# A change to a kernel

A Trainium2 kernel in raw Bass. Each change is traced through the code before it is run; then its result is given, and at the end why.

## The inputs

From the reference program:

~~~python
kernel_name = 'mk_adj_preln_d1_adj_r2_12b02e'
~~~

The reference program's inputs, by name, type and shape:

~~~text
x: float32 [8, 1024, 256]
adj: float32 [8, 1024, 1024]
L0_gnn_W1: float32 [512, 256]
L0_gnn_b1: float32 [512]
L0_gnn_gamma: float32 [512]
L0_gnn_beta: float32 [512]
L0_gnn_W2: float32 [256, 512]
L0_gnn_b2: float32 [256]
~~~

## The kernel

This version passes the check below. Parts that the changes do not touch are left out, as marked.

~~~python
from contextlib import ExitStack
import concourse.bass as bass
from concourse import mybir
ALU = mybir.AluOpType
ACT = mybir.ActivationFunctionType
RMAX = bass.bass_isa.ReduceOp.max
F32 = mybir.dt.float32
F16 = mybir.dt.float16
BF16 = mybir.dt.bfloat16
U32 = mybir.dt.uint32
P = 128
BANK = 512
HI, LO = 0, 1
H0_SCALE = 2.0 ** 8
PT_SCALE = 2.0 ** -7
W_SCALE = 2.0 ** 8
ZN_SCALE = 2.0 ** 4
XW_SCALE = 2.0 ** -7
BIAS_ROOM = 2.0 ** -8
TINY = 2.0 ** -100
LEAST = 2.0 ** -126
EXPONENT = 0x7F800000
EPS = 1e-5
class Batch:
    def __init__(self, loop, offset):
        self.loop, self.offset, self.slot = loop, offset, offset % 2
    def next(self, k):
        return Batch(self.loop, self.offset + k)
    def index(self):
        return self.loop + self.offset
    def count(self, per_batch, more):
        return self.loop * per_batch + (self.offset * per_batch + more)
def wait_reuse(eng, sem, value):
    if not (isinstance(value, int) and value <= 0):
        eng.wait_ge(sem, value)
def hypergraph_block(nc, x, adj, first_weights, w1t, b1, gamma, beta, w2t, b2, out):
    N, C, DIN = x.shape
    DH = w1t.shape[1]
    DOUT = w2t.shape[1]
    T = C // P
    DT = DIN // P
    HT_ = DH // P
    assert C == 1024 and T == 8 and DIN == DOUT == 256 and DH == BANK and N % 2 == 0 and N >= 4
    ONE = DIN
    LO_AT = DIN + 8
    HL = LO_AT + DIN
    GROUPS = 4
    GT = T // GROUPS
    QUARTERS = 4
    QT = T // QUARTERS
    X_STEPS, Z_STEPS, N_STEPS = 11, 11, 5
    EARLY_DEGREES = (3, 5)
    Z_BEHIND = 2
    ZRING = 6
    RING = 8
    BIAS_BANK, DEGREE_BANK = 7, 6
    WPARTS = 3
    CT_FIRST = 6
    PER_BATCH = 5 * T + 4
    with ExitStack() as ctx:
        def sb(name, shape, dt=F32):
            return ctx.enter_context(nc.sbuf_tensor(name, shape, dt))
        def sem(name):
            return ctx.enter_context(nc.semaphore(name))
        adj_in = sb("adj_in", [P, T, C])
        inc = sb("incidence", [P, 2, T, C], BF16)
        inc_t = sb("incidence_t", [P, 2, T, T, P], BF16)
        x_in = sb("x_in", [P, T, DIN])
        u = sb("h0_ring", [P, 2, GT, DIN])
        h0 = sb("h0_split", [P, T, HL], F16)
        res = sb("residual", [P, 2, T, DOUT])
        edge = sb("edge_means", [P, T, 2, DIN], F16)
        pt = sb("pt_split", [P, DT, 2, C], F16)
        z = sb("z", [P, T, DH])
        zt = z[:, :, :].bitcast(F16).rearrange("p t (k c) -> p t k c", c=P)
        zs = sb("z_split_ring", [P, ZRING, 2, DH], F16)
        xw = sb("xw_split", [P, T, 2, DOUT], F16)
        xf = sb("xw_ring", [P, 2, DOUT])
        w1s = sb("w1_split", [P, DT, 2, DH], F16)
        w2s = sb("w2_split", [P, HT_, 2, DOUT], F16)
        b1_row = sb("b1_row", [P, DH])
        b2_row = sb("b2_row", [P, DOUT])
        bw_row = sb("bias_w2_row", [P, DOUT])
        edge_w = sb("edge_weights", [P, C])
        junk = sb("junk", [P, C])
# ... lines 86 to 93 left out
        be = sb("edge_inverse", [P, 2, T])
        gb = sb("gamma_beta", [P, 2, HT_])
        w_col = sb("first_weight_columns", [P, WPARTS, T])
        w_part = sb("first_weight_parts", [P, T, WPARTS], BF16)
# ... lines 98 to 102 left out
        spare = xw[:, :, :, :].rearrange("p t s o -> p (t s o)").bitcast(F32)
        w2f = spare[:, 0:HT_ * DOUT].rearrange("p (h o) -> p h o", o=DOUT)
        gf = spare[:, HT_ * DOUT:2 * HT_ * DOUT].rearrange("p (h o) -> p h o", o=DOUT)
        beta_cols = zs[:, 0:2, :, :].rearrange("p r s h -> p (r s h)").bitcast(F32)[:, 0:HT_ * P].rearrange("p (t m) -> p t m", m=P)
        acc_ring = ctx.enter_context(nc.psum_tensor("acc", [P, RING, BANK], F32))
        def place(stage, b, i):
            first = isinstance(b.loop, int) and b.offset == 0
            opening = isinstance(b.loop, int) and b.offset < 2
            last = isinstance(b.loop, int) and b.offset == N - 1
            k = b.offset
            if stage == "A":
                at = (0, 2 * T + 4)[k] if opening else 8 * T + PER_BATCH * (k - 2)
            elif stage == "B":
                at = T if first else 4 * T + 4 + PER_BATCH * (k - 1)
            elif stage == "C":
                at = T + 4 if first else 6 * T + PER_BATCH * (k - 1)
            elif stage == "D":
                at = 3 * T + 4 + PER_BATCH * k - (T if last else 0)
            elif stage == "E":
                at = 5 * T + PER_BATCH * k - (T + 4 if last else 0)
            else:
                at = 7 * T + PER_BATCH * k - (2 * T + 4 if last else 0)
            return (at + i) % RING
        def bank(stage, b, i):
            return acc_ring[:, place(stage, b, i), :]
        def u_tile(b, t):
            return res[:, b.slot, t, :] if b.offset < 2 else u[:, t // GT % 2, t % GT, :]
        def u_group(b, g):
            return res[:, b.slot, GT * g:GT * (g + 1), :] if b.offset < 2 else u[:, g % 2, :, :]
        def counts(b, half):
            at = place("A", b, T // 2 * half)
            return acc_ring[:, at:at + T // 2, ONE]
        x_loaded = sem("x_loaded")
        w_loaded = sem("w_loaded")
        adj_loaded = [sem(f"adj_loaded{q}") for q in range(QUARTERS)]
        x_first = sem("x_first")
        weights_loaded = sem("weights_loaded")
        w1_loaded = sem("w1_loaded")
        rows_loaded = sem("rows_loaded")
        stored = [sem(f"stored{q}") for q in range(QUARTERS)]
        ones_set = sem("ones_set")
        max_here = sem("max_here")
        max_all = sem("max_all")
        bias_step = sem("bias_step")
        w1_scale = sem("w1_scale")
        w2_scale = sem("w2_scale")
        x_half = sem("x_half")
        z_half = sem("z_half")
        col_loaded = sem("col_loaded")
        col_step = sem("col_step")
        first_degree = sem("first_degree")
        deg_read = sem("deg_read")
        b2_loaded = sem("b2_loaded")
        res_base = sem("res_base")
        w2_loaded = sem("w2_loaded")
        beta_ready = sem("beta_ready")
        gamma_w2 = sem("gamma_w2")
        bias_done = sem("bias_done")
        bias_read = sem("bias_read")
        w_hi = sem("w_hi")
        w_ready = sem("w_ready")
# ... lines 164 to 198 left out
        def rows(ap, b):
            if isinstance(b.loop, int):
                part = ap[b.offset:b.offset + 1]
            else:
                part = ap[bass.ds(b.index(), 1)]
            return part.rearrange("b (p t) d -> p (b t) d", t=T)
        block = ctx.enter_context(nc.Block())
        @block.sync
        def _(sp):
            def load_x(b):
                if 1 <= b.offset <= 2:
                    sp.wait_ge(x_added, b.count(T, 0))
                else:
                    wait_reuse(sp, res_ready, b.count(T, 0))
                sp.dma_start(x_in[:, :, :], rows(x, b)).then_inc(x_loaded, 16)
            def load_adj(b, q):
                wait_reuse(sp, inc_ready, b.count(T, QT * (q + 1) - T))
                sp.dma_start(adj_in[:, QT * q:QT * (q + 1), :],
                             rows(adj, b)[:, QT * q:QT * (q + 1), :]).then_inc(adj_loaded[q], 16)
            def load_edge_weights(b):
                if b.offset > 1:
                    sp.wait_ge(deg_done, b.count(T, 0))
                if isinstance(b.loop, int):
                    first = adj[b.offset:b.offset + 1, 0, :]
                else:
                    first = adj[bass.ds(b.index(), 1), 0, :]
                sp.dma_start(edge_w[:, :], first.to_broadcast([P, C])).then_inc(w_loaded, 16)
            def transpose_inc(b, q):
                ts = slice(QT * q, QT * (q + 1))
                sp.dma_start_transpose(inc_t[:, b.slot, ts, :, :].rearrange("p a k c -> p (a k) c"),
                                       inc[:, b.slot, ts, :].rearrange("p a e -> p (a e)"))\
                    .then_inc(inc_t_ready[q], 16)
            def transpose_z(b, q):
                slot = QT * q % ZRING
                sp.dma_start_transpose(zt[:, QT * q:QT * (q + 1), :, :].rearrange("p a k c -> p (a k) c"),
                                       zs[:, slot:slot + QT, :, :].rearrange("p a b h -> p (a b h)"))\
                    .then_inc(zt_ready[q], 16)
            def store(b, q):
                ts = slice(QT * q, QT * (q + 1))
                sp.dma_start(rows(out, b)[:, ts, :], res[:, b.slot, ts, :]).then_inc(stored[q], 16)
            def step(b, load=True, turn_h=True, turn_z=True):
                if turn_h:
                    load_edge_weights(b.next(2))
                for q in range(QUARTERS):
                    if turn_z:
                        sp.wait_ge(zs_ready, b.count(T, T + QT * (q + 1)))
                    if turn_h and q == QUARTERS - 1:
                        sp.wait_ge(inc_ready, b.count(QUARTERS, 3 * QUARTERS) * QT)
                    if turn_z and not turn_h:
                        transpose_z(b.next(1), q)
                        continue
                    sp.wait_ge(out_ready, b.count(QUARTERS, q + 1) * QT)
                    store(b, q)
                    if turn_z:
                        transpose_z(b.next(1), q)
                if turn_z and not turn_h:
                    for q in range(QUARTERS):
                        sp.wait_ge(out_ready, b.count(QUARTERS, q + 1) * QT)
                        store(b, q)
                if turn_h:
                    for q in range(QUARTERS):
                        transpose_inc(b.next(2), q)
                if load:
                    load_x(b.next(3))
                    for q in range(QUARTERS):
                        load_adj(b.next(3), q)
            b0, nxt = Batch(0, 0), Batch(0, 1)
            x_rows = rows(x, b0)
            sp.dma_start(x_in[:, 0:T // 2, :], x_rows[:, 0:T // 2, :]).then_inc(x_first, 16)
            sp.dma_start(x_in[:, T // 2:T, :], x_rows[:, T // 2:T, :]).then_inc(x_loaded, 16)
            for q in range(QUARTERS):
                load_adj(b0, q)
            sp.dma_start(gb[:, 1, :], beta).then_inc(weights_loaded, 16)
            sp.dma_start(gb[:, 0, :], gamma).then_inc(weights_loaded, 16)
            sp.dma_start(w_col[:, 0, :], first_weights).then_inc(col_loaded, 16)
            sp.dma_start(w1f, w1t.rearrange("(t p) h -> p t h", p=P)).then_inc(w1_loaded, 16)
            sp.dma_start(w2f, w2t.rearrange("(t p) o -> p t o", p=P)).then_inc(w2_loaded, 16)
            sp.dma_start(b2_row[:, :], b2.to_broadcast([P, DOUT])).then_inc(b2_loaded, 16)
            for q in range(2):
                sp.wait_ge(inc_ready, QT * (q + 1))
                transpose_inc(b0, q)
            load_x(nxt)
            for q in range(2, QUARTERS):
                sp.wait_ge(inc_ready, QT * (q + 1))
                transpose_inc(b0, q)
            for q in range(QUARTERS):
                load_adj(nxt, q)
            sp.dma_start(b1_row[:, :], b1.to_broadcast([P, DH])).then_inc(rows_loaded, 16)
            load_edge_weights(nxt)
            for q in range(QUARTERS - 1):
                sp.wait_ge(inc_ready, T + QT * (q + 1))
                transpose_inc(nxt, q)
            sp.wait_ge(inc_ready, 2 * T)
            transpose_inc(nxt, QUARTERS - 1)
            for q in range(QUARTERS):
                sp.wait_ge(zs_ready, QT * (q + 1))
                transpose_z(b0, q)
            load_x(Batch(0, 2))
            for q in range(QUARTERS):
                load_adj(Batch(0, 2), q)
            for n in range(N - 3):
                step(Batch(0, n))
            step(Batch(0, N - 3), load=False)
            step(Batch(0, N - 2), load=False, turn_h=False)
            step(Batch(0, N - 1), load=False, turn_h=False, turn_z=False)
            for q in range(QUARTERS):
                sp.wait_ge(stored[q], 16 * N)
        @block.gpsimd
        def _(pool):
            nc.gpsimd.memset(h0[:, :, ONE:ONE + 1], 1.0).then_inc(ones_set, 1)
            def add_h0(b):
                for t in range(T):
                    pool.wait_ge(u_ready, b.count(T, t + 1))
                    nc.gpsimd.tensor_tensor(x_in[:, t, :], x_in[:, t, :], u_tile(b, t), ALU.add).then_inc(x_added, 1)
                pool.wait_ge(x_added, b.count(T, T))
            def add_b2(b):
                for t in range(T):
                    if t % QT == 0:
                        wait_reuse(pool, stored[t // QT], b.count(16, -16))
                    nc.gpsimd.tensor_tensor(res[:, b.slot, t, :], x_in[:, t, :], b2_row[:, :],
                                            ALU.add).then_inc(res_ready, 1)
            pool.wait_ge(weights_loaded, 32)
            for ht in range(HT_):
                last = nc.gpsimd.tensor_copy(beta_cols[:, ht, :], gb[:, 1, ht:ht + 1].to_broadcast([P, P]))
            last.then_inc(beta_ready, 1)
            pool.wait_ge(max_here, 1)
            nc.gpsimd.partition_all_reduce(wall[:, 0:2], wm[:, 0:2], P, RMAX).then_inc(max_all, 1)
            pool.wait_ge(w_hi, 1)
            pool.wait_ge(x_step, 2 * X_STEPS)
            nc.gpsimd.tensor_tensor(w1s[:, :, LO, :], w1f, w1s[:, :, HI, :], ALU.subtract).then_inc(w_ready, 1)
            pool.wait_ge(c_drained, T // 2)
            for t in range(T):
                nc.gpsimd.tensor_tensor(res[:, 1, t, :], x_in[:, t, :], res[:, 1, t, :], ALU.add).then_inc(x_added, 1)
            pool.wait_ge(w_hi, 2)
            nc.gpsimd.tensor_tensor(w2s[:, :, LO, :], gf, w2s[:, :, HI, :], ALU.subtract).then_inc(w_ready, 1)
            pool.wait_ge(x_added, 2 * T)
            add_h0(Batch(0, 2))
            pool.wait_ge(b2_loaded, 16)
            for slot in range(2):
                for t in range(T):
                    nc.gpsimd.tensor_tensor(res[:, slot, t, :], res[:, slot, t, :], b2_row[:, :],
                                            ALU.add).then_inc(res_ready, 1)
            add_b2(Batch(0, 2))
            for n in range(1, N - 2):
                add_h0(Batch(0, n + 2))
                add_b2(Batch(0, n + 2))
        @block.tensor
        def _(pe):
            def first_stage_a():
                b = Batch(0, 0)
                order = [(ct, et) for ct in range(CT_FIRST) for et in range(T)]
                order += [(ct, et) for et in range(T) for ct in range(CT_FIRST, T)]
                pe.wait_ge(ones_set, 1)
                for ct, et in order:
                    if et == 0:
                        pe.wait_ge(inc_ready, ct + 1)
                        pe.wait_ge(h0_ready, ct // GT + 1)
                    acc = bank("A", b, et)
                    cols = slice(P * et, P * (et + 1))
                    nc.tensor.matmul(acc[:, 0:ONE + 1], inc[:, b.slot, ct, cols], h0[:, ct, 0:ONE + 1],
                                     start=(ct == 0), stop=False)
                    last = nc.tensor.matmul(acc[:, 0:DIN], inc[:, b.slot, ct, cols], h0[:, ct, LO_AT:HL],
                                            start=False, stop=(ct == T - 1))
                    if ct == T - 1:
                        last.then_inc(a_done, 1)
            def bias_times_w2():
                pe.wait_ge(beta_ready, 1)
                pe.wait_ge(w2_loaded, 16)
                for ht in range(HT_):
                    last = nc.tensor.matmul(acc_ring[:, BIAS_BANK, 0:DOUT], beta_cols[:, ht, :], w2f[:, ht, :],
                                            start=(ht == 0), stop=(ht == HT_ - 1))
                last.then_inc(bias_done, 1)
            def first_degrees():
                pe.wait_ge(col_step, 5)
                for ct in range(T):
                    for et in range(T):
                        last = nc.tensor.matmul(acc_ring[:, DEGREE_BANK, WPARTS * ct:WPARTS * (ct + 1)],
                                                inc_t[:, 0, ct, et, :], w_part[:, et, :],
                                                start=(et == 0), stop=(et == T - 1))
                last.then_inc(first_degree, 1)
            def first_stage_b():
                b = Batch(0, 0)
                for half in range(2):
                    if half == 1:
                        bias_times_w2()
                    for q in (2 * half, 2 * half + 1):
                        pe.wait_ge(inc_t_ready[q], 16)
                    if half == 1:
                        first_degrees()
                    for et in range(T):
                        if half == 0:
                            pe.wait_ge(t1_ready, max(et + 1, 2))
                        for dt in range(DT):
                            acc = bank("B", b, 2 * half + dt)
                            for part in (HI, LO):
                                last = nc.tensor.matmul(acc[:, :], edge[:, et, part, P * dt:P * (dt + 1)],
                                                        inc_t[:, b.slot, 4 * half:4 * (half + 1), et, :],
                                                        start=(et == 0 and part == HI), stop=(et == T - 1 and part == LO))
                            if et == T - 1:
                                last.then_inc(b_done, 1)
            def stage_a(b):
                opening = isinstance(b.loop, int) and b.offset < 2
                pe.wait_ge(inc_ready, b.count(T, T))
                pe.wait_ge(h0_ready, b.count(GROUPS, GROUPS))
                for et in range(T):
                    if opening:
                        pe.wait_ge(c_drained, et + 1)
                    else:
# ... lines 407 to 409 left out
                    for ct in range(T):
                        nc.tensor.matmul(acc[:, 0:ONE + 1], inc[:, b.slot, ct, cols], h0[:, ct, 0:ONE + 1],
                                         start=(ct == 0), stop=False)
                        last = nc.tensor.matmul(acc[:, 0:DIN], inc[:, b.slot, ct, cols], h0[:, ct, LO_AT:HL],
                                                start=False, stop=(ct == T - 1))
                    last.then_inc(a_done, 1)
            def stage_b(b):
                for j in range(4):
                    dt, half = j % 2, j // 2
                    if dt == 0:
                        for q in (2 * half, 2 * half + 1):
                            pe.wait_ge(inc_t_ready[q], b.count(16, 16))
                    if not (isinstance(b.loop, int) and b.offset == 0):
                        pe.wait_ge(xf_ready, b.next(-1).count(T, j + 1))
                    acc = bank("B", b, j)
                    for et in range(T):
                        if j == 0:
                            pe.wait_ge(t1_ready, b.count(T, et + 1))
                        for part in (HI, LO):
                            last = nc.tensor.matmul(acc[:, :], edge[:, et, part, P * dt:P * (dt + 1)],
                                                    inc_t[:, b.slot, 4 * half:4 * (half + 1), et, :],
                                                    start=(et == 0 and part == HI), stop=(et == T - 1 and part == LO))
                    last.then_inc(b_done, 1)
            def stage_c(b):
                if isinstance(b.loop, int) and b.offset == 0:
                    pe.wait_ge(w_ready, 1)
                for t in range(T):
                    pe.wait_ge(pt_ready, b.count(4, 2 * (t // 4 + 1)))
                    if isinstance(b.loop, int) and b.offset == 0 and place("C", b, t) == DEGREE_BANK:
                        pe.wait_ge(deg_read, 1)
                    if isinstance(b.loop, int) and b.offset == 0 and place("C", b, t) == BIAS_BANK:
                        pe.wait_ge(bias_read, 1)
                    if not (isinstance(b.loop, int) and b.offset == 0):
                        pe.wait_ge(t2_ready, b.next(-1).count(T, t + 1))
                    acc = bank("C", b, t)
                    k = 0
                    for dt in range(DT):
                        for left, right in ((HI, HI), (HI, LO), (LO, HI)):
                            last = nc.tensor.matmul(acc[:, :], pt[:, dt, left, P * t:P * (t + 1)],
                                                    w1s[:, dt, right, :], start=(k == 0), stop=(k == 3 * DT - 1))
                            k += 1
                    last.then_inc(c_done, 1)
            def stage_d(b):
                final = isinstance(b.loop, int) and b.offset == N - 1
                if isinstance(b.loop, int) and b.offset == 0:
                    pe.wait_ge(w_ready, 2)
                for t in range(T):
                    if final:
                        pe.wait_ge(out_ready, b.next(-1).count(T, t + 1))
                    else:
                        pe.wait_ge(t1_ready, b.next(1).count(T, t + 1))
                    acc = bank("D", b, t)
                    if t % QT == 0:
                        pe.wait_ge(zt_ready[t // QT], b.count(16, 16))
                    k = 0
                    for ht in range(HT_):
                        for left, right in ((HI, HI), (HI, LO), (LO, HI)):
                            last = nc.tensor.matmul(acc[:, 0:DOUT], zt[:, t, HT_ * left + ht, :],
                                                    w2s[:, ht, right, :], start=(k == 0), stop=(k == 3 * HT_ - 1))
                            k += 1
                    last.then_inc(d_done, 1)
            def stage_e(b):
                final = isinstance(b.loop, int) and b.offset == N - 1
                for et in range(T):
                    if final:
# ... lines 475 to 480 left out
                    for ct in range(T):
                        if et == 0:
                            pe.wait_ge(xw_ready, b.count(T, ct + 1))
                        for part in (HI, LO):
                            last = nc.tensor.matmul(acc[:, 0:DOUT], inc[:, b.slot, ct, P * et:P * (et + 1)],
                                                    xw[:, ct, part, :],
                                                    start=(ct == 0 and part == HI), stop=(ct == T - 1 and part == LO))
                    last.then_inc(e_done, 1)
            def stage_f(b):
                final = isinstance(b.loop, int) and b.offset == N - 1
                for ct in range(T):
                    if final:
                        pe.wait_ge(t2_ready, b.count(T, ct + 1))
                    else:
                        pe.wait_ge(c_drained, b.next(1).count(T, ct + 1))
                    acc = bank("F", b, ct)
                    for et in range(T):
                        if ct == 0:
                            pe.wait_ge(t2_ready, b.count(T, et + 1))
                        for part in (HI, LO):
                            last = nc.tensor.matmul(acc[:, 0:DOUT], inc_t[:, b.slot, ct, et, :],
                                                    edge[:, et, part, :],
                                                    start=(et == 0 and part == HI), stop=(et == T - 1 and part == LO))
                    last.then_inc(f_done, 1)
            first_stage_a()
            first_stage_b()
            stage_c(Batch(0, 0))
            stage_a(Batch(0, 1))
            for n in range(N - 2):
                stage_d(Batch(0, n))
                stage_b(Batch(0, n + 1))
                stage_e(Batch(0, n))
                stage_c(Batch(0, n + 1))
                stage_f(Batch(0, n))
                stage_a(Batch(0, n + 2))
            stage_d(Batch(0, N - 2))
            stage_b(Batch(0, N - 1))
            stage_e(Batch(0, N - 2))
            stage_c(Batch(0, N - 1))
            stage_f(Batch(0, N - 2))
            stage_d(Batch(0, N - 1))
            stage_e(Batch(0, N - 1))
            stage_f(Batch(0, N - 1))
        @block.scalar
        def _(act):
            def copy(o, i, **kw):
                return nc.scalar.activation(o, i, ACT.Copy, **kw)
            def root_x(b):
                act.wait_ge(x_step, b.count(X_STEPS, 4))
                nc.scalar.activation(x_ln[:, 1, :], x_ln[:, 0, :], ACT.Sqrt).then_inc(x_step, 1)
            def h0_tiles(b, g):
                if g == 0:
                    act.wait_ge(x_step, b.count(X_STEPS, X_STEPS))
                relu_tiles(b, g)
            def relu_tiles(b, g):
                if b.offset > 1:
                    act.wait_ge(x_added, b.count(T, GT * (g - 1)))
                    act.wait_ge(h0_ready, b.count(GROUPS, g - 1))
                for i in range(GT):
                    t = GT * g + i
                    nc.scalar.activation(u_tile(b, t), x_in[:, t, :], ACT.Relu, scale=x_ln[:, 4, t:t + 1],
                                         bias=x_ln[:, 6, t:t + 1]).then_inc(u_ready, 1)
            def h0_hi_part(b, g):
                act.wait_ge(u_ready, b.count(T, GT * (g + 1)))
                if g == 0:
                    wait_reuse(act, a_done, b.count(T, 0))
                copy(h0[:, GT * g:GT * (g + 1), 0:DIN], u_group(b, g), scale=H0_SCALE).then_inc(h0_hi, 1)
            def z_split(b, t):
                if t == 0 and b.offset == 0:
                    act.wait_ge(z_half, Z_STEPS)
                elif t == (T // 2 if b.offset == 0 else 0):
# ... lines 552 to 560 left out
            def drain_b(b, j):
                act.wait_ge(b_done, b.count(4, j + 1))
                if j == 0:
                    wait_reuse(act, c_done, b.count(T, 0))
                dt, half = j % 2, j // 2
                copy(pt[:, dt, HI, BANK * half:BANK * (half + 1)], bank("B", b, j), scale=PT_SCALE).then_inc(pt_hi, 1)
            def phase_b(b, bx):
                drain_b(b, 0)
# ... lines 569 to 583 left out
            def z_relu_tile(b, t):
                act.wait_ge(c_drained, b.count(T, t + 1))
                nc.scalar.activation(z[:, t, :], z[:, t, :], ACT.Relu).then_inc(z_relu, 1)
            def root_z(b):
                act.wait_ge(z_step, b.count(Z_STEPS, 4))
                nc.scalar.activation(z_ln[:, 1, :], z_ln[:, 0, :], ACT.Sqrt).then_inc(z_step, 1)
            def phase_c(b):
                for t in range(T):
                    z_relu_tile(b, t)
                root_z(b)
                for t in range(T):
                    z_split(b, t)
            def phase_d(b):
                for t in range(T):
                    act.wait_ge(xf_ready, b.count(T, t + 1))
                    copy(xw[:, t, HI, :], xf[:, t % 2, :]).then_inc(xw_hi, 1)
            def phase_e(b):
                if isinstance(b.loop, int) and b.offset == N - 1:
                    act.wait_ge(f_done, b.count(T, 0))
                else:
                    act.wait_ge(b_done, b.count(4, 8))
                for et in range(T):
                    act.wait_ge(e_done, b.count(T, et + 1))
                    copy(edge[:, et, HI, :], bank("E", b, et)[:, 0:DOUT], scale=be[:, b.slot, et:et + 1]).then_inc(t2_hi, 1)
            def t1_hi_part(b, et):
                act.wait_ge(be_step, b.count(4, 2 * (et // (T // 2)) + 2))
                copy(edge[:, et, HI, :], bank("A", b, et)[:, 0:DIN], scale=be[:, b.slot, et:et + 1]).then_inc(t1_hi, 1)
            def phase_a(b):
                act.wait_ge(f_done, b.count(T, -T))
                for et in range(T):
                    t1_hi_part(b, et)
            b0, b1_ = Batch(0, 0), Batch(0, 1)
            act.wait_ge(ones_set, 1)
            nc.scalar.activation(wm[:, 3:4], h0[:, 0, ONE:ONE + 1], ACT.Sqrt)
            act.wait_ge(x_half, 4)
            nc.scalar.activation(x_ln[:, 1, 0:T // 2], x_ln[:, 0, 0:T // 2], ACT.Sqrt).then_inc(x_half, 1)
            act.wait_ge(x_half, X_STEPS)
            for g in range(GROUPS // 2):
                relu_tiles(b0, g)
                h0_hi_part(b0, g)
            act.wait_ge(x_step, 4)
            nc.scalar.activation(x_ln[:, 1, T // 2:T], x_ln[:, 0, T // 2:T], ACT.Sqrt).then_inc(x_step, 1)
            act.wait_ge(x_step, X_STEPS)
            for g in range(GROUPS // 2, GROUPS):
                relu_tiles(b0, g)
                h0_hi_part(b0, g)
            act.wait_ge(weights_loaded, 32)
            act.wait_ge(w2_loaded, 16)
            for ht in range(HT_):
                last = copy(gf[:, ht, :], w2f[:, ht, :], scale=gb[:, 0, ht:ht + 1])
            last.then_inc(gamma_w2, 1)
            for et in range(T):
                t1_hi_part(b0, et)
            act.wait_ge(w1_scale, 5)
            copy(w1s[:, :, HI, :], w1f, scale=wr[:, 2:3])
            copy(w1f, w1f, scale=wr[:, 2:3]).then_inc(w_hi, 1)
            root_x(b1_)
            drain_b(b0, 0)
            drain_b(b0, 1)
            for g in range(GROUPS):
                h0_tiles(b1_, g)
                h0_hi_part(b1_, g)
            drain_b(b0, 2)
            drain_b(b0, 3)
            z_relu_tile(b0, 0)
            act.wait_ge(w2_scale, 5)
            copy(w2s[:, :, HI, :], gf, scale=wr[:, 3:4])
            z_relu_tile(b0, 1)
            copy(gf, gf, scale=wr[:, 3:4]).then_inc(w_hi, 1)
            for t in range(2, T // 2 + 1):
# ... lines 654 to 687 left out
        def _(dve):
            V = nc.vector
# ... lines 690 to 703 left out
            def inverse_root(ln, step_sem, b, steps, scale, ts=slice(0, T)):
                s, root, y, tmp, rstd = (ln[:, i, ts] for i in range(5))
                dve.wait_ge(step_sem, b.count(steps, 5))
                V.reciprocal(y, root).then_inc(step_sem, 1)
                dve.wait_ge(step_sem, b.count(steps, 6))
                V.tensor_tensor(tmp, y, y, ALU.mult).then_inc(step_sem, 1)
                dve.wait_ge(step_sem, b.count(steps, 7))
                V.tensor_tensor(tmp, tmp, s, ALU.mult).then_inc(step_sem, 1)
                dve.wait_ge(step_sem, b.count(steps, 8))
                V.tensor_scalar(tmp, tmp, -0.5 * scale, 1.5 * scale, ALU.mult, ALU.add).then_inc(step_sem, 1)
                dve.wait_ge(step_sem, b.count(steps, 9))
                V.tensor_tensor(rstd, tmp, y, ALU.mult).then_inc(step_sem, 1)
                dve.wait_ge(step_sem, b.count(steps, 10))
                V.scalar_tensor_tensor(out=ln[:, 6, ts], in0=ln[:, 5, ts], scalar=-1.0, in1=rstd, op0=ALU.mult,
                                       op1=ALU.mult).then_inc(step_sem, 1)
            def x_stats(b):
                dve.wait_ge(x_loaded, b.count(16, 16))
                for t in range(T):
                    V.bn_stats(stat[:, t, :], x_in[:, t, :]).then_inc(x_stat, 1)
                variance(x_ln, x_stat, x_step, b, X_STEPS, DIN)
            def h0_lo(b, g):
                dve.wait_ge(h0_hi, b.count(GROUPS, g + 1))
                ts = slice(GT * g, GT * (g + 1))
                V.scalar_tensor_tensor(out=h0[:, ts, LO_AT:HL], in0=u_group(b, g), scalar=H0_SCALE,
                                       in1=h0[:, ts, 0:DIN], op0=ALU.mult, op1=ALU.subtract).then_inc(h0_ready, 1)
            def incidence(b, q):
                dve.wait_ge(adj_loaded[q], b.count(16, 16))
                if q == 0:
                    wait_reuse(dve, e_done, b.count(T, -T))
                for ct in range(QT * q, QT * (q + 1)):
                    V.tensor_scalar(inc[:, b.slot, ct, :], adj_in[:, ct, :], 0.0, None,
                                    ALU.not_equal).then_inc(inc_ready, 1)
            def degree(b, ct):
                if ct == 0:
                    dve.wait_ge(w_loaded, b.count(16, 0))
                    dve.wait_ge(inc_ready, b.count(T, T))
                wait_reuse(dve, deg_done, b.count(T, ct))
                V.scalar_tensor_tensor(out=junk[:, :], in0=inc[:, b.slot, ct, :], scalar=1.0, in1=edge_w[:, :],
                                       op0=ALU.mult, op1=ALU.mult,
                                       accum_out=deg[:, ct:ct + 1]).then_inc(deg_done, 1)
# ... lines 744 to 757 left out
            def second_degree_factor(b):
                V.tensor_scalar(dn2[:, b.slot, :], dn_tmp[:, 2, :], wr[:, 5:6], None, ALU.mult).then_inc(dn_step, 1)
            def b_lo(b, j):
                dve.wait_ge(pt_hi, b.count(4, j + 1))
                dt, half = j % 2, j // 2
                cols = slice(BANK * half, BANK * (half + 1))
                V.scalar_tensor_tensor(out=pt[:, dt, LO, cols], in0=bank("B", b, j), scalar=PT_SCALE,
                                       in1=pt[:, dt, HI, cols], op0=ALU.mult, op1=ALU.subtract).then_inc(pt_ready, 1)
# ... lines 766 to 786 left out
            def drain_c(b, t):
                dve.wait_ge(c_done, b.count(T, t + 1))
                V.scalar_tensor_tensor(out=z[:, t, :], in0=bank("C", b, t)[:, :], scalar=dn1[:, b.slot, t:t + 1],
                                       in1=b1_row[:, :], op0=ALU.mult, op1=ALU.add).then_inc(c_drained, 1)
            def z_stats(b, t):
                dve.wait_ge(z_relu, b.count(T, t + 1))
                V.bn_stats(stat[:, t, :], z[:, t, :]).then_inc(z_stat, 1)
            def phase_c(b):
                for t in range(T + 1):
                    if t < T:
                        if t == 0:
                            dve.wait_ge(dn_step, b.count(N_STEPS, N_STEPS))
                            wait_reuse(dve, d_done, b.count(T, 0))
                        drain_c(b, t)
                    if t >= 1:
                        z_stats(b, t - 1)
                variance(z_ln, z_stat, z_step, b, Z_STEPS, DH)
            def z_lo(b, t):
                dve.wait_ge(zs_hi, b.count(T, t + 1))
                V.tensor_tensor(zs[:, t % ZRING, LO, :], z[:, t, :], zs[:, t % ZRING, HI, :],
                                ALU.subtract).then_inc(zs_ready, 1)
            def phase_d(b, bd=None):
                def add_bias(t):
                    dve.wait_ge(d_done, b.count(T, t + 1))
                    if t >= 2:
                        dve.wait_ge(xw_ready, b.count(T, t - 1))
                    V.scalar_tensor_tensor(out=xf[:, t % 2, :], in0=bank("D", b, t)[:, 0:DOUT], scalar=XW_SCALE,
                                           in1=bw_row[:, :], op0=ALU.mult, op1=ALU.add).then_inc(xf_ready, 1)
                def xw_lo(t):
                    dve.wait_ge(xw_hi, b.count(T, t + 1))
                    V.tensor_tensor(xw[:, t, LO, :], xf[:, t % 2, :], xw[:, t, HI, :],
                                    ALU.subtract).then_inc(xw_ready, 1)
                for t in range(T):
                    add_bias(t)
                    if t >= 1:
                        xw_lo(t - 1)
                    if bd is not None and t in EARLY_DEGREES:
                        degree(bd, EARLY_DEGREES.index(t))
                xw_lo(T - 1)
            def phase_e(b, bd):
                for et in range(T):
                    dve.wait_ge(t2_hi, b.count(T, et + 1))
                    V.scalar_tensor_tensor(out=edge[:, et, LO, :], in0=bank("E", b, et)[:, 0:DOUT],
                                           scalar=be[:, b.slot, et:et + 1], in1=edge[:, et, HI, :],
                                           op0=ALU.mult, op1=ALU.subtract).then_inc(t2_ready, 1)
                    ct = et + len(EARLY_DEGREES)
                    if bd is not None and ct < T:
                        degree(bd, ct)
                    if bd is not None and ct == T:
                        node_inverse(bd)
            def phase_f(b, bi, bz):
                if bz is not None:
                    inverse_root(z_ln, z_step, bz, Z_STEPS, ZN_SCALE)
                for ct in range(T):
                    if bi is not None and ct < QUARTERS:
                        incidence(bi, ct)
                    dve.wait_ge(f_done, b.count(T, ct + 1))
                    dve.wait_ge(res_ready, b.count(T, ct + 1))
                    if ct == 0:
                        dve.wait_ge(dn_step, b.count(N_STEPS, N_STEPS))
                    V.scalar_tensor_tensor(out=res[:, b.slot, ct, :], in0=bank("F", b, ct)[:, 0:DOUT],
                                           scalar=dn2[:, b.slot, ct:ct + 1], in1=res[:, b.slot, ct, :],
                                           op0=ALU.mult, op1=ALU.add).then_inc(out_ready, 1)
                    if bz is not None and ct >= Z_BEHIND:
                        z_lo(bz, ct - Z_BEHIND)
            def edge_inverse(b, half):
                hs = slice(T // 2 * half, T // 2 * (half + 1))
                dve.wait_ge(a_done, b.count(T, T // 2 * (half + 1)))
                V.tensor_scalar(be_cnt[:, hs], counts(b, half), 1.0, None, ALU.max).then_inc(be_step, 1)
                dve.wait_ge(be_step, b.count(4, 2 * half + 1))
                V.reciprocal(be[:, b.slot, hs], be_cnt[:, hs]).then_inc(be_step, 1)
            def t1_lo_part(b, et):
                dve.wait_ge(t1_hi, b.count(T, et + 1))
                V.scalar_tensor_tensor(out=edge[:, et, LO, :], in0=bank("A", b, et)[:, 0:DIN],
                                       scalar=be[:, b.slot, et:et + 1], in1=edge[:, et, HI, :],
                                       op0=ALU.mult, op1=ALU.subtract).then_inc(t1_ready, 1)
            def phase_a(b, bz):
                for et in range(T):
                    if et % (T // 2) == 0:
                        edge_inverse(b, et // (T // 2))
                    if et < Z_BEHIND:
                        z_lo(bz, T - Z_BEHIND + et)
                    t1_lo_part(b, et)
            def split_weights():
                dve.wait_ge(col_loaded, 16)
                V.tensor_copy(w_part[:, :, 0], w_col[:, 0, :]).then_inc(col_step, 1)
                for k in range(1, WPARTS):
                    dve.wait_ge(col_step, 2 * k - 1)
                    V.tensor_tensor(w_col[:, k, :], w_col[:, k - 1, :], w_part[:, :, k - 1],
                                    ALU.subtract).then_inc(col_step, 1)
                    dve.wait_ge(col_step, 2 * k)
                    V.tensor_copy(w_part[:, :, k], w_col[:, k, :]).then_inc(col_step, 1)
            def largest(i, src):
                return V.tensor_reduce(wm[:, i:i + 1], src, mybir.AxisListType.XY, ALU.max,
                                       apply_absolute_value=True)
            def factor(i, step_sem, power):
                dve.wait_ge(max_all, 1)
                V.tensor_scalar(wall[:, i:i + 1], wall[:, i:i + 1], TINY, None, ALU.max).then_inc(step_sem, 1)
                dve.wait_ge(step_sem, 1)
                V.tensor_scalar(wp[:, i:i + 1].bitcast(U32), wall[:, i:i + 1].bitcast(U32), EXPONENT, None,
                                ALU.bitwise_and).then_inc(step_sem, 1)
                dve.wait_ge(step_sem, 2)
                V.reciprocal(wr[:, i:i + 1], wp[:, i:i + 1]).then_inc(step_sem, 1)
                V.tensor_scalar(wr[:, 4 + i:5 + i], wp[:, i:i + 1], power, None, ALU.mult).then_inc(step_sem, 1)
                dve.wait_ge(step_sem, 4)
                V.tensor_scalar(wr[:, 2 + i:3 + i], wr[:, i:i + 1], W_SCALE, None, ALU.mult).then_inc(step_sem, 1)
            b0, nxt = Batch(0, 0), Batch(0, 1)
            lower, upper = slice(0, T // 2), slice(T // 2, T)
            dve.wait_ge(x_first, 16)
            for t in range(T // 2):
                V.bn_stats(stat[:, t, :], x_in[:, t, :]).then_inc(x_stat, 1)
            variance(x_ln, x_stat, x_half, b0, X_STEPS, DIN, lower)
            dve.wait_ge(x_loaded, 16)
            for t in range(T // 2, T):
                V.bn_stats(stat[:, t, :], x_in[:, t, :]).then_inc(x_stat, 1)
                if t == T // 2 + 1:
                    inverse_root(x_ln, x_half, b0, X_STEPS, 1.0, lower)
            incidence(b0, 0)
            h0_lo(b0, 0)
            variance(x_ln, x_stat, x_step, b0, X_STEPS, DIN, upper)
            h0_lo(b0, 1)
            inverse_root(x_ln, x_step, b0, X_STEPS, 1.0, upper)
            incidence(b0, 1)
            h0_lo(b0, 2)
            incidence(b0, 2)
            h0_lo(b0, 3)
            incidence(b0, 3)
            for g in range(GROUPS):
                ts = slice(GT * g, GT * (g + 1))
                V.tensor_tensor(res[:, 0, ts, :], x_in[:, ts, :], res[:, 0, ts, :], ALU.add).then_inc(x_added, GT)
            split_weights()
            dve.wait_ge(w1_loaded, 16)
            largest(0, w1f)
            dve.wait_ge(gamma_w2, 1)
            largest(1, gf).then_inc(max_here, 1)
            for half in range(2):
                edge_inverse(b0, half)
                for et in range(T // 2 * half, T // 2 * (half + 1)):
                    t1_lo_part(b0, et)
            factor(0, w1_scale, 1.0 / (H0_SCALE * PT_SCALE * W_SCALE))
            x_stats(nxt)
            inverse_root(x_ln, x_step, nxt, X_STEPS, 1.0)
            b_lo(b0, 0)
            b_lo(b0, 1)
            dve.wait_ge(bias_done, 1)
            largest(2, acc_ring[:, BIAS_BANK:BIAS_BANK + 1, 0:DOUT]).then_inc(bias_step, 1)
            V.tensor_copy(bw_row[:, :], acc_ring[:, BIAS_BANK, 0:DOUT]).then_inc(bias_read, 1)
            dve.wait_ge(bias_step, 1)
            V.scalar_tensor_tensor(out=wall[:, 1:2], in0=wm[:, 2:3], scalar=BIAS_ROOM, in1=wall[:, 1:2],
                                   op0=ALU.mult, op1=ALU.max).then_inc(bias_step, 1)
            dve.wait_ge(bias_step, 2)
            factor(1, w2_scale, 1.0 / (ZN_SCALE * W_SCALE * XW_SCALE))
            incidence(nxt, 0)
            h0_lo(nxt, 0)
            dve.wait_ge(first_degree, 1)
            V.tensor_reduce(deg[:, :], acc_ring[:, DEGREE_BANK, 0:WPARTS * T].rearrange("p (t k) -> p t k", k=WPARTS),
                            mybir.AxisListType.X, ALU.add).then_inc(deg_done, T)
            dve.wait_ge(deg_done, T)
            dve.sem_inc(deg_read, 1)
            node_inverse(b0)
            h0_lo(nxt, 1)
            incidence(nxt, 1)
            h0_lo(nxt, 2)
            b_lo(b0, 2)
            b_lo(b0, 3)
            dve.wait_ge(rows_loaded, 16)
            dve.wait_ge(dn_step, N_STEPS - 1)
            drain_c(b0, 0)
            incidence(nxt, 2)
            drain_c(b0, 1)
# ... lines 957 to 983 left out
            dve.wait_ge(w2_scale, 5)
            dve.wait_ge(bias_read, 1)
            V.tensor_scalar(bw_row[:, :], bw_row[:, :], wr[:, 1:2], ZN_SCALE * W_SCALE * XW_SCALE,
                            ALU.mult, ALU.mult).then_inc(bias_step, 1)
            second_degree_factor(b0)
            z_lo(b0, 4)
# ... lines 990 to 1015 left out
def kernel(x, adj, L0_gnn_W1, L0_gnn_b1, L0_gnn_gamma, L0_gnn_beta, L0_gnn_W2, L0_gnn_b2):
# ... lines 1017 to 1019 left out
    arrays = {
# ... lines 1021 to 1025 left out
        "gamma": np.ascontiguousarray(np.transpose(np.reshape(L0_gnn_gamma, (-1, P)))),
        "beta": np.ascontiguousarray(np.transpose(np.reshape(L0_gnn_beta, (-1, P)))),
        "w2t": np.ascontiguousarray(np.transpose(L0_gnn_W2)),
        "b2": np.ascontiguousarray(np.reshape(L0_gnn_b2, (1, -1))),
    }
    nc = bacc.Bacc("TRN2", target_bir_lowering=False, num_devices=1)
    ins = [nc.dram_tensor(name, a.shape, mybir.dt.from_np(a.dtype), kind="ExternalInput").ap()
           for name, a in arrays.items()]
    out = nc.dram_tensor("out", arrays["x"].shape, F32, kind="ExternalOutput").ap()
# ... lines 1035 to 1037 left out
~~~

## The check

Each version is built for the chip and then run in the instruction-level simulator with its race detector on. The run must end, and the outputs must be finite and agree with the reference within bounds. A version can fail by a data race, a semaphore race, a deadlock, NaN or inf, wrong values, a read of memory that it has not written, or a refusal by the build. The simulator fills memory that was never written with NaN and refuses most reads of bytes that still belong to an earlier tile.

## Change 1, to the kernel above

~~~diff
--- before.py
+++ after.py
@@ -53,7 +53,8 @@
     Z_BEHIND = 2
     ZRING = 6
     RING = 8
-    BIAS_BANK, DEGREE_BANK = 7, 6
+    BIAS_BANK, DEGREE_BANK = 6, 5
+    BIAS_AT = LO_AT
     WPARTS = 3
     CT_FIRST = 6
     PER_BATCH = 5 * T + 4
@@ -129,6 +130,7 @@
             return res[:, b.slot, t, :] if b.offset < 2 else u[:, t // GT % 2, t % GT, :]
         def u_group(b, g):
             return res[:, b.slot, GT * g:GT * (g + 1), :] if b.offset < 2 else u[:, g % 2, :, :]
+        bias_sums = acc_ring[:, BIAS_BANK:BIAS_BANK + 2, BIAS_AT:BIAS_AT + P]
         def counts(b, half):
             at = place("A", b, T // 2 * half)
             return acc_ring[:, at:at + T // 2, ONE]
@@ -137,6 +139,7 @@
         adj_loaded = [sem(f"adj_loaded{q}") for q in range(QUARTERS)]
         x_first = sem("x_first")
         weights_loaded = sem("weights_loaded")
+        beta_loaded = sem("beta_loaded")
         w1_loaded = sem("w1_loaded")
         rows_loaded = sem("rows_loaded")
         stored = [sem(f"stored{q}") for q in range(QUARTERS)]
@@ -266,13 +269,13 @@
             x_rows = rows(x, b0)
             sp.dma_start(x_in[:, 0:T // 2, :], x_rows[:, 0:T // 2, :]).then_inc(x_first, 16)
             sp.dma_start(x_in[:, T // 2:T, :], x_rows[:, T // 2:T, :]).then_inc(x_loaded, 16)
+            sp.dma_start(w2f, w2t.rearrange("(t p) o -> p t o", p=P)).then_inc(w2_loaded, 16)
+            sp.dma_start(gb[:, 1, :], beta).then_inc(beta_loaded, 16)
             for q in range(QUARTERS):
                 load_adj(b0, q)
-            sp.dma_start(gb[:, 1, :], beta).then_inc(weights_loaded, 16)
             sp.dma_start(gb[:, 0, :], gamma).then_inc(weights_loaded, 16)
             sp.dma_start(w_col[:, 0, :], first_weights).then_inc(col_loaded, 16)
             sp.dma_start(w1f, w1t.rearrange("(t p) h -> p t h", p=P)).then_inc(w1_loaded, 16)
-            sp.dma_start(w2f, w2t.rearrange("(t p) o -> p t o", p=P)).then_inc(w2_loaded, 16)
             sp.dma_start(b2_row[:, :], b2.to_broadcast([P, DOUT])).then_inc(b2_loaded, 16)
             for q in range(2):
                 sp.wait_ge(inc_ready, QT * (q + 1))
@@ -317,7 +320,7 @@
                         wait_reuse(pool, stored[t // QT], b.count(16, -16))
                     nc.gpsimd.tensor_tensor(res[:, b.slot, t, :], x_in[:, t, :], b2_row[:, :],
                                             ALU.add).then_inc(res_ready, 1)
-            pool.wait_ge(weights_loaded, 32)
+            pool.wait_ge(beta_loaded, 16)
             for ht in range(HT_):
                 last = nc.gpsimd.tensor_copy(beta_cols[:, ht, :], gb[:, 1, ht:ht + 1].to_broadcast([P, P]))
             last.then_inc(beta_ready, 1)
@@ -364,9 +367,10 @@
             def bias_times_w2():
                 pe.wait_ge(beta_ready, 1)
                 pe.wait_ge(w2_loaded, 16)
-                for ht in range(HT_):
-                    last = nc.tensor.matmul(acc_ring[:, BIAS_BANK, 0:DOUT], beta_cols[:, ht, :], w2f[:, ht, :],
-                                            start=(ht == 0), stop=(ht == HT_ - 1))
+                for half in range(2):
+                    for ht in range(HT_):
+                        last = nc.tensor.matmul(bias_sums[:, half, :], beta_cols[:, ht, :],
+                                                w2f[:, ht, P * half:P * (half + 1)], start=(ht == 0), stop=(ht == HT_ - 1))
                 last.then_inc(bias_done, 1)
             def first_degrees():
                 pe.wait_ge(col_step, 5)
@@ -379,8 +383,6 @@
             def first_stage_b():
                 b = Batch(0, 0)
                 for half in range(2):
-                    if half == 1:
-                        bias_times_w2()
                     for q in (2 * half, 2 * half + 1):
                         pe.wait_ge(inc_t_ready[q], 16)
                     if half == 1:
@@ -435,10 +437,10 @@
                     pe.wait_ge(w_ready, 1)
                 for t in range(T):
                     pe.wait_ge(pt_ready, b.count(4, 2 * (t // 4 + 1)))
+                    if isinstance(b.loop, int) and b.offset == 0 and place("C", b, t) == BIAS_BANK:
+                        pe.wait_ge(bias_read, 1)
                     if isinstance(b.loop, int) and b.offset == 0 and place("C", b, t) == DEGREE_BANK:
                         pe.wait_ge(deg_read, 1)
-                    if isinstance(b.loop, int) and b.offset == 0 and place("C", b, t) == BIAS_BANK:
-                        pe.wait_ge(bias_read, 1)
                     if not (isinstance(b.loop, int) and b.offset == 0):
                         pe.wait_ge(t2_ready, b.next(-1).count(T, t + 1))
                     acc = bank("C", b, t)
@@ -502,6 +504,7 @@
                                                     edge[:, et, part, :],
                                                     start=(et == 0 and part == HI), stop=(et == T - 1 and part == LO))
                     last.then_inc(f_done, 1)
+            bias_times_w2()
             first_stage_a()
             first_stage_b()
             stage_c(Batch(0, 0))
@@ -627,7 +630,7 @@
             for g in range(GROUPS // 2, GROUPS):
                 relu_tiles(b0, g)
                 h0_hi_part(b0, g)
-            act.wait_ge(weights_loaded, 32)
+            act.wait_ge(weights_loaded, 16)
             act.wait_ge(w2_loaded, 16)
             for ht in range(HT_):
                 last = copy(gf[:, ht, :], w2f[:, ht, :], scale=gb[:, 0, ht:ht + 1])
@@ -914,7 +917,6 @@
             for g in range(GROUPS):
                 ts = slice(GT * g, GT * (g + 1))
                 V.tensor_tensor(res[:, 0, ts, :], x_in[:, ts, :], res[:, 0, ts, :], ALU.add).then_inc(x_added, GT)
-            split_weights()
             dve.wait_ge(w1_loaded, 16)
             largest(0, w1f)
             dve.wait_ge(gamma_w2, 1)
@@ -924,13 +926,14 @@
                 for et in range(T // 2 * half, T // 2 * (half + 1)):
                     t1_lo_part(b0, et)
             factor(0, w1_scale, 1.0 / (H0_SCALE * PT_SCALE * W_SCALE))
+            split_weights()
             x_stats(nxt)
             inverse_root(x_ln, x_step, nxt, X_STEPS, 1.0)
             b_lo(b0, 0)
             b_lo(b0, 1)
             dve.wait_ge(bias_done, 1)
-            largest(2, acc_ring[:, BIAS_BANK:BIAS_BANK + 1, 0:DOUT]).then_inc(bias_step, 1)
-            V.tensor_copy(bw_row[:, :], acc_ring[:, BIAS_BANK, 0:DOUT]).then_inc(bias_read, 1)
+            largest(2, bias_sums).then_inc(bias_step, 1)
+            V.tensor_copy(bw_row[:, :].rearrange("p (a o) -> p a o", o=P), bias_sums).then_inc(bias_read, 1)
             dve.wait_ge(bias_step, 1)
             V.scalar_tensor_tensor(out=wall[:, 1:2], in0=wm[:, 2:3], scalar=BIAS_ROOM, in1=wall[:, 1:2],
                                    op0=ALU.mult, op1=ALU.max).then_inc(bias_step, 1)
~~~

### Trace

1. The diff, hunk by hunk.
- Constants: `BIAS_BANK` 7→6, `DEGREE_BANK` 6→5, new `BIAS_AT = LO_AT` = 264.
- New view `bias_sums`: banks 6 and 7, columns 264:392, shape [128, 2, 128].
- New semaphore `beta_loaded`.
- SP: the `w2f` and beta loads move ahead of the adj loads; beta increments `beta_loaded`; only gamma increments `weights_loaded`.
- Pool: waits `beta_loaded` 16.
- `bias_times_w2`: two groups, one per bank, 128 columns each.
- `first_stage_b`: the bias call leaves, with its waits on `beta_ready` and `w2_loaded`.
- `stage_c`: the `bias_read` and `deg_read` waits swap, with new bank numbers.
- PE: `bias_times_w2()` runs first.
- ACT: `weights_loaded` 32→16.
- DVE: `split_weights()` moves after `factor(0, ...)`; `largest(2, ...)` and the `bw_row` copy read `bias_sums`.

2. Load semaphores. `beta_loaded`, `weights_loaded` and `w2_loaded` each have one DMA of 16 and waits of 16. ACT reads `gb[:, 0, ...]` after gamma's count; Pool reads `gb[:, 1, ...]` after beta's. The two DMAs write disjoint bytes. `w2f` lies in `spare` and the SP load is its first writer. Each wait has exactly one source.

3. Can the early bias call stall PE? `beta_ready` needs only `beta_loaded`, and Pool's only earlier instruction is the memset. `w2_loaded` comes from the third SP DMA, which has no wait before it. No cycle forms. Operands: `beta_cols[:, ht, :]` is [128,128] fp32, the `w2f` slice [128,128] fp32, the output [128,128] at byte 1056 of one bank, ending at byte 1568 of 2048. These are legal.

4. Does stage A destroy the bias sums? Batch 0 stage A uses banks `(0 + et) % 8` = 0..7, columns `0:ONE + 1` = 0:257. The first matmul in banks 6 and 7 has `start=(ct == 0)`. The Trainium skill, PSUM — Partial Sum Buffer, states that such a matmul clears the written-bits of the whole bank but not the data, that unwritten bytes stay readable, and that matmuls start and complete in program order. Both bias groups therefore finish before stage A starts, and columns 264:392 are outside 0:257. Each bias group opens with its own `start` in its own bank. The sums survive stage A.

5. Stage B and the degrees of batch 0. B banks are `(8 + j) % 8` = 0..3. `first_degrees` writes bank 5, columns 0:24, which held A's et = 5. A's readers of bank 5 are ACT `t1_hi_part(b0, 5)`, DVE `t1_lo_part(b0, 5)` and `edge_inverse(b0, 1)`. In half 0, `pe.wait_ge(t1_ready, max(et + 1, 2))` reaches 8 at et = 7, before `first_degrees`. `t1_ready` 6 follows `t1_hi` 6, which follows `be_step` 4. Bank 5 is free. The groups ct = 0..7 run one after another, so a later `start` clears bits of finished groups only.

6. The moved `split_weights()`. PE waits `col_step` 5 at half 1. On DVE, `split_weights` now follows `t1_lo_part(b0, 7)` and `factor(0)`. `factor(0)` waits `max_all`, which Pool raises after `max_here`; that needs `w1_loaded` and `gamma_w2`, neither depending on stage B. `col_step` runs 1 (copy), 2, 3 (k = 1), 4, 5 (k = 2). PE's wait is met without a cycle.

7. DVE's reads of `bias_sums`. They follow `dve.wait_ge(bias_done, 1)`, so the bytes are written. Who else touches banks 6 and 7 at that time? PE's A writes there ended before `a_done` 8, which `edge_inverse(b0, 1)` waited for. ACT's reads of banks 6 and 7 ended at `t1_hi` 8, which `t1_lo_part(b0, 7)` waited for. PE meanwhile runs B half 1 (banks 2, 3), degrees (bank 5) and C t = 0 (bank 4). ACT's `drain_b` reads banks 0..3. The rearranged `bw_row` is [128, 2, 128], with half a at output columns 128a, matching `w2f[:, ht, P * half:P * (half + 1)]`. The XY reduce covers both banks. No other engine is in those banks until stage C reaches them.

8. Stage C of batch 0. `at = T + 4` = 12, so t = 0..7 uses banks 4, 5, 6, 7, 0, 1, 2, 3, all 512 columns.
- t = 0, bank 4: `pt_ready` 2, after `t1_ready` 8.
- t = 1, bank 5 = `DEGREE_BANK`: waits `deg_read`, raised after `dve.wait_ge(deg_done, T)` on the degree reduce.
- t = 2, bank 6 = `BIAS_BANK`: waits `bias_read` 1.
- t = 3, bank 7: no wait of its own, but it follows t = 2 on PE, and the single copy that raises `bias_read` reads both banks.
- t = 4..7: `pt_ready` 4, unchanged.

9. Is the read by `largest(2, bias_sums)` also ordered before C t = 2? It increments `bias_step`, not `bias_read`, and PE does not wait on `bias_step`. A second chain closes this: DVE executes `dve.wait_ge(bias_step, 1)` right after the copy, later `dve.sem_inc(deg_read, 1)`, and PE waits `deg_read` at t = 1, before it writes bank 6 or 7. The reduce has completed before either write.

10. Is the earlier `deg_read` wait reachable? DVE reaches it through `factor(1)`, `incidence(nxt, 0)`, `h0_lo(nxt, 0)` and `first_degree`. `incidence(nxt, 0)` waits on an adj load gated by `load_x(nxt)` (`x_added` 8) and `inc_ready`; its `e_done` count is 8 − 8 = 0. `h0_lo(nxt, 0)` needs ACT's `h0_hi` 5, which follows `drain_b(b0, 1)`, `x_step` 22 and `a_done` 8. None of these needs `c_done`, so blocking PE at t = 1 rather than t = 2 closes no cycle. `drain_c(b0, 0)` comes after `deg_read` on DVE.

11. Overwrites of the bias operands. `beta_cols` aliases `zs` and `w2f` aliases `xw`; PE now reads them earlier than before. `zs` is written by `z_split` and `z_lo`, behind stage C; `xw` is written behind `d_done`. Both follow later matmuls on PE, which complete after the bias matmuls. The body of `z_split` is left out, as are the tails of the ACT and DVE programs; the diff does not alter them.

12. Neighbours of the moved DVE lines. `largest(0, w1f)` keeps its `w1_loaded` wait. `split_weights` touches only `w_col` and `w_part`, chained by `col_step` after `col_loaded`. `x_stats(nxt)` has its own `x_loaded` wait. `first_stage_b` loses waits that guarded only the bias operands. A later stage A in banks 5–7 (batch 1, `at` = 20) opens with `start` at ct = 0 and waits `c_drained`, so no stale bits are used.

13. Weighing. No semaphore count, cycle or shape fault appeared. The riskiest new access is the DVE read of `bias_sums` in banks 6 and 7, which stage A re-opened in between and stage C later overwrites in full. Disjoint columns (0:257 against 264:392) preserve the data, `t1_hi` 8 and `a_done` 8 clear the banks for the read, and `pe.wait_ge(deg_read, 1)` with `pe.wait_ge(bias_read, 1)` hold back the overwrite. The version should pass; the remaining risk is how the simulator treats bytes whose bits a later `start` cleared.

Verdict before the run: it passes the check (chance of passing: 84 in 100).

### Result

The version passed the check.

## Why change 1 passed

A near version failed with a data race:

~~~text
PsumBankConflict: PSUM bank conflict (core 0): DVE READ(acc) and the earlier PE WRITE(acc) both use PSUM bank 6, partitions 0-31, and nothing orders them: the earlier instruction is PE instruction #232 and engine DVE is only synchronized with PE instructions through #168.
Prior Instruction I-807 :  PE Matmult out=[dt.float32@acc_set+3093:[[4096, 128], [1, 3]]] in=[dt.bfloat16@first_weight_parts_set+21:[[24, 128], [1, 3]], dt.bfloat16@incidence_t_set+8064:[[16384, 128], [1, 128]]] start_tensor_calc=False stop_tensor_calc=True tile_size=(128, 128) tile_position=(0, 0)  update:S[first_degree]++1
[cut]
~~~

From that version to this one:

~~~diff
--- before.py
+++ after.py
@@ -54,5 +54,5 @@
     ZRING = 6
     RING = 8
-    DEGREE_BANK = 6
+    BIAS_BANK, DEGREE_BANK = 6, 5
     BIAS_AT = LO_AT
     WPARTS = 3
@@ -131,5 +131,5 @@
         def u_group(b, g):
             return res[:, b.slot, GT * g:GT * (g + 1), :] if b.offset < 2 else u[:, g % 2, :, :]
-        bias_sums = acc_ring[:, 6:8, BIAS_AT:BIAS_AT + P]
+        bias_sums = acc_ring[:, BIAS_BANK:BIAS_BANK + 2, BIAS_AT:BIAS_AT + P]
         def counts(b, half):
             at = place("A", b, T // 2 * half)
@@ -438,7 +438,8 @@
                 for t in range(T):
                     pe.wait_ge(pt_ready, b.count(4, 2 * (t // 4 + 1)))
+                    if isinstance(b.loop, int) and b.offset == 0 and place("C", b, t) == BIAS_BANK:
+                        pe.wait_ge(bias_read, 1)
                     if isinstance(b.loop, int) and b.offset == 0 and place("C", b, t) == DEGREE_BANK:
                         pe.wait_ge(deg_read, 1)
-                        pe.wait_ge(bias_read, 1)
                     if not (isinstance(b.loop, int) and b.offset == 0):
                         pe.wait_ge(t2_ready, b.next(-1).count(T, t + 1))
~~~

The change holds because each PSUM bank it re-assigns has one engine in it at a time. The rule comes from the Trainium skill, PSUM — Partial Sum Buffer: two engines in one bank and quadrant collide even on disjoint columns.

The weakest place is the DVE read of `bias_sums` in banks 6 and 7. It waits on `bias_done`, and DVE is otherwise ordered with PE only up to `b_done` 2, the end of stage B half 0, which reaches it through the `pt_hi` 2 wait of `b_lo(b0, 1)`. `first_degree` is waited for later, before the degree reduce, so `first_degrees` can still be running on PE during the read.

The line that keeps it right is `BIAS_BANK, DEGREE_BANK = 6, 5`, which sends those matmuls to bank 5. The near version kept `DEGREE_BANK = 6`. Its message names I-807, the last degree matmul (`update:S[first_degree]++1`, offset 3093 = 6·512 + 21), against a DVE read of bank 6. The printed part of the message does not name the read, but the matmul count places it: 8 bias, 128 stage A and 32 stage B matmuls make #168, and 64 degree matmuls make #232. DVE is therefore past `b_lo(b0, 1)` and before its `first_degree` wait, where its only reads of bank 6 are the two of `bias_sums`, the first being `largest(2, bias_sums)`. Columns 21:24 and 264:392 are disjoint, and the conflict is still reported.

Bank 5 is free because `pe.wait_ge(t1_ready, max(et + 1, 2))` reaches 8 before `first_degrees`. Stage C waits `deg_read` at bank 5 (t = 1) and `bias_read` at bank 6 (t = 2). The bias data survives stage A because `start` clears bits, not data. Behaviour on a chip is not run.

The trace in hindsight. The forecast was right. Step 7 decided it: it listed what PE runs during the DVE read of banks 6 and 7 and placed the degree matmuls in bank 5, the placement that the near version lacked. Steps 5, 8 and 9 closed the reuse of banks 5 to 7. Step 4 overstates one link: program order makes matmuls start and complete in order, so the bias writes land before stage A's writes, but it does not make them finish before stage A's first matmul starts. Step 11 rested partly on left-out lines (`z_split` and the ACT and DVE tails), and step 10 passed through left-out helpers such as `variance`. The result settles step 13's doubt for the simulator only: bytes whose written-bits a later `start` cleared stayed readable with their values. It also confirms step 10's finding of no cycle at the earlier `deg_read` wait.

To carry over. When a PSUM result is moved to another bank or column range, list every matmul that can be in flight during its DVE or ACT read and compare by bank, not by column. A wait on the producer's semaphore does not order the read against later matmuls into the same bank.
